# A change to a kernel

A Trainium2 kernel in Tile for eight cores. Each change is traced through the code before it is run; then its result is given, and at the end why.

## The inputs

From the reference program:

~~~python
kernel_name = 'mk_prb_d1_jaxref_r8_554655'
~~~

The reference program's inputs, by name, type and shape, before any split over the cores:

~~~text
L0_attn_hidden_states: bfloat16 [4, 512, 256]
L0_attn_Wi: bfloat16 [256, 256]
L0_attn_Wf: bfloat16 [256, 256]
L0_attn_Wg: bfloat16 [256, 256]
L0_attn_Wo: bfloat16 [256, 256]
L0_attn_gnorm_w: bfloat16 [256]
L0_ffn_w_router: bfloat16 [256, 128]
L0_ffn_w_gate: bfloat16 [256, 1024]
L0_ffn_w_up: bfloat16 [256, 1024]
L0_ffn_w_down: bfloat16 [128, 256]
L0_ffn_amplitudes: bfloat16 [128, 8, 2]
L0_ffn_expert_scale: bfloat16 [128]
L0_ffn_shared_w_gate: bfloat16 [256, 256]
L0_ffn_shared_w_up: bfloat16 [256, 256]
L0_ffn_shared_w_down: bfloat16 [256, 256]
~~~

## The kernel

This version passes the check below.

~~~python
from concourse import mybir, bass
from concourse.masks import make_identity
from concourse.replica_groups import logical_to_physical_core_id, get_dma_mask_from_physical, CoreAddress
F32 = mybir.dt.float32
BF = mybir.dt.bfloat16
ACT = mybir.ActivationFunctionType
OP = mybir.AluOpType
ET = mybir.EngineType
MARK = -float(2 ** 100)
def input_shard_spec():
    return {"L0_attn_hidden_states": (("core_a", "core_b"), "hbm", None)}
def route(arm, frm, to):
    base = arm.logical - arm.logical % 8
    src = logical_to_physical_core_id(base + frm, arm.node_id_4)
    dst = logical_to_physical_core_id(base + to, arm.node_id_4)
    a = CoreAddress.from_physical(dst)
    return a.pnc, a.rid, get_dma_mask_from_physical(src, dst)
def kernel(tc, ins, outs):
    nc = tc.nc
    x_d = ins["L0_attn_hidden_states"]
    out = outs[0]
    H, E, K, I = 256, 128, 8, 128
    V, A, P, G = nc.vector, nc.scalar, nc.tensor, nc.gpsimd
    with (
        tc.sbuf_pool(name="sb", bufs=1) as sb,
        tc.psum_pool(name="pm", bufs=1) as pm,
        tc.manual_schedule(engines={ET.PE, ET.DVE, ET.Activation, ET.Pool, ET.SP}),
    ):
        def T(name, shape, dt=BF):
            return sb.tile(shape, dt, name=name)
        def PS(bank, shape, dt=F32):
            return pm.tile(shape, dt, name="mm", offset=bank * 2048)
        carry = T("carry", [128, 2])
        every = [T(f"every{j}", [128, 8, H]) for j in range(2)]
        x = T("x", [128, 2, H])
        wr = T("wr", [128, 2, E])
        wf = T("wf", [128, 2, H])
        wi = T("wi", [128, 2, H])
        wg = T("wg", [128, 2, H])
        wo = T("wo", [128, 2, H])
        gn = T("gn", [128, 2])
        amp = T("amp", [128, K, 2])
        esc = T("esc", [128, 1])
        wgate = T("wgate", [128, 2, K * I])
        wup = T("wup", [128, 2, K * I])
        wdn = T("wdn", [128, H])
        sg = T("sg", [128, 2, 2 * I])
        su = T("su", [128, 2, 2 * I])
        sd = T("sd", [128, 2, H])
        def kp(ap):
            return ap.rearrange("(c p) n -> p c n", p=128)
        for j in range(2):
            nc.sync.dma_start(out=x[:, j, :], in_=x_d[0, j * 128:(j + 1) * 128, :])
        nc.sync.dma_start(out=wr[:], in_=kp(ins["L0_ffn_w_router"][:, :]))
        nc.sync.dma_start(out=wf[:], in_=kp(ins["L0_attn_Wf"][:, :]))
        nc.sync.dma_start(out=wi[:], in_=kp(ins["L0_attn_Wi"][:, :]))
        nc.sync.dma_start(out=wg[:], in_=kp(ins["L0_attn_Wg"][:, :]))
        nc.sync.dma_start(out=wo[:], in_=kp(ins["L0_attn_Wo"][:, :]))
        for n in range(2):
            s = slice(n * 512, (n + 1) * 512)
            nc.sync.dma_start(out=wgate[:, :, s], in_=kp(ins["L0_ffn_w_gate"][:, s]))
            nc.sync.dma_start(out=wup[:, :, s], in_=kp(ins["L0_ffn_w_up"][:, s]))
            if n == 0:
                nc.sync.dma_start(out=esc[:], in_=ins["L0_ffn_expert_scale"][:].rearrange("(p o) -> p o", o=1))
        nc.sync.dma_start(out=sg[:], in_=kp(ins["L0_ffn_shared_w_gate"][:, :]))
        nc.sync.dma_start(out=su[:], in_=kp(ins["L0_ffn_shared_w_up"][:, :]))
        nc.sync.dma_start(out=sd[:], in_=kp(ins["L0_ffn_shared_w_down"][:, :]))
        nc.sync.dma_start(out=wdn[:], in_=ins["L0_ffn_w_down"][:, :])
        ident = T("ident", [128, 128])
        ones = T("ones", [128, 128])
        mhalf = T("mhalf", [128, 2], F32)
        warm = T("warm", [128, 1], F32)
        zc = T("zc", [128, 2, E + 4], F32)
        o = T("o", [128, 2, 256])
        V.memset(ones[:], 1.0)
        V.memset(warm[:], 0.0)
        V.memset(mhalf[:], -0.5)
        V.memset(zc[:, :, E:], 3.0e38)
        V.memset(o[:, :, 255:256], 0.0)
        make_identity(nc, ident[:])
        A.activation(out=warm[:], in_=warm[:], func=ACT.Exp)
        wps = PS(0, [128, 128])
        def dummy(n):
            for _ in range(n):
                P.matmul(wps[:], lhsT=ones[:], rhs=ones[:], start=True, stop=True)
        dummy(18)
        with tc.collective(
            replica_groups=[list(range(8))],
            shared_outs=[carry[:], every[0][:, 1:8, :], every[1][:, 1:8, :]],
            sems=7,
        ) as cc:
            G.dma_start(out=gn[:], in_=ins["L0_attn_gnorm_w"][:].rearrange("(c p) -> p c", p=128))
            G.dma_start(out=amp[:], in_=ins["L0_ffn_amplitudes"][:, :, :])
            pid = V.partition_id()
            par = pid % 2
            st = T("st", [128, 2, 6], F32)
            mv = T("mv", [128, 2, 2], F32)
            vare = T("vare", [128, 2], F32)
            rstd = T("rstd", [128, 2], F32)
            negm = T("negm", [128, 2], F32)
            xn = T("xn", [128, 2, H])
            xT = T("xT", [128, 2, 256])
            xnT = T("xnT", [128, 2, 256])
            sbc = T("sbc", [128, E], F32)
            rep = T("rep", [128, 2, E + 4], F32)
            top = T("top", [128, 2, 8], F32)
            nb = T("nb", [128, 2], F32)
            zs = T("zs", [128, 2], F32)
            ws = T("ws", [128, 2], F32)
            ex = T("ex", [128, 2, E], F32)
            wsel = T("wsel", [128, 2, E])
            den = T("den", [128, 2], F32)
            rden = T("rden", [128, 2], F32)
            V.bn_stats(out=st[:, 0, :], in_=x[:, 0, :])
            V.bn_aggr(out=mv[:, 0, :], in_=st[:, 0, :])
            V.bn_stats(out=st[:, 1, :], in_=x[:, 1, :])
            V.tensor_scalar(out=vare[:, 0:1], in0=mv[:, 0, 1:2], scalar1=1e-5, scalar2=None, op0=OP.add)
            V.bn_aggr(out=mv[:, 1, :], in_=st[:, 1, :])
            V.tensor_scalar(out=negm[:, 0:1], in0=mv[:, 0, 0:1], scalar1=-1.0, scalar2=None, op0=OP.mult)
            V.tensor_scalar(out=vare[:, 1:2], in0=mv[:, 1, 1:2], scalar1=1e-5, scalar2=None, op0=OP.add)
            V.tensor_scalar(out=negm[:, 1:2], in0=mv[:, 1, 0:1], scalar1=-1.0, scalar2=None, op0=OP.mult)
            for j in range(2):
                G.tensor_tensor(out=rstd[:, j:j + 1], in0=vare[:, j:j + 1], in1=mhalf[:, 0:1], op=OP.pow)
            gnf = T("gnf", [128, 2], F32)
            G.tensor_scalar(out=gnf[:], in0=gn[:], scalar1=-0.25, scalar2=1.0, op0=OP.mult, op1=OP.mult)
            def wtrans(w, nm, bank):
                wT = T(nm, [128, 2, H])
                p = PS(bank, [128, 2, H], BF)
                for c in range(2):
                    for r in range(2):
                        P.transpose(p[:, c, r * 128:(r + 1) * 128], w[:, r, c * 128:(c + 1) * 128], ident[:])
                return wT, p
            def xn_tile(j, bank):
                p = PS(bank, [128, 2, 128], BF)
                V.tensor_scalar(out=xn[:, j, :], in0=x[:, j, :], scalar1=negm[:, j:j + 1], scalar2=rstd[:, j:j + 1], op0=OP.add, op1=OP.mult)
                for c in range(2):
                    P.transpose(p[:, c, :], xn[:, j, c * 128:(c + 1) * 128], ident[:])
                return p
            xtp = [PS(1 + k, [128, 2, 128], BF) for k in range(2)]
            for j in range(2):
                for c in range(2):
                    P.transpose(xtp[j][:, c, :], x[:, j, c * 128:(c + 1) * 128], ident[:])
                A.copy(out=xT[:, :, j * 128:(j + 1) * 128], in_=xtp[j][:])
            dummy(2)
            sp = PS(3, [128, E])
            for c in range(2):
                P.matmul(sp[:], lhsT=ones[:], rhs=wr[:, c, :], start=c == 0, stop=c == 1)
            A.copy(out=sbc[:], in_=sp[:])
            zp = PS(4, [128, 2, E])
            for j in range(2):
                for c in range(2):
                    P.matmul(zp[:, j, :], lhsT=xT[:, c, j * 128:(j + 1) * 128], rhs=wr[:, c, :], start=c == 0, stop=c == 1)
            wfT, wfp = wtrans(wf, "wfT", 5)
            A.copy(out=wfT[:], in_=wfp[:])
            xnp0 = xn_tile(0, 6)
            V.scalar_tensor_tensor(out=zc[:, 0, 0:E], in0=sbc[:], scalar=negm[:, 0:1], in1=zp[:, 0, :], op0=OP.mult, op1=OP.add)
            wiT, wip = wtrans(wi, "wiT", 7)
            A.copy(out=wiT[:], in_=wip[:])
            xnp1 = xn_tile(1, 1)
            V.tensor_copy(out=xnT[:, :, 0:128], in_=xnp0[:])
            V.scalar_tensor_tensor(out=zc[:, 1, 0:E], in0=sbc[:], scalar=negm[:, 1:2], in1=zp[:, 1, :], op0=OP.mult, op1=OP.add)
            V.tensor_copy(out=xnT[:, :, 128:256], in_=xnp1[:])
            wgT, wgp = wtrans(wg, "wgT", 2)
            A.copy(out=wgT[:], in_=wgp[:])
            woT, wop = wtrans(wo, "woT", 3)
            for j in range(2):
                V.max(out=top[:, j, :], in_=zc[:, j, :])
            V.match_replace(out=rep[:, 0, :], in_to_replace=top[:, 0, :], in_values=zc[:, 0, :], imm_value=MARK)
            V.scalar_tensor_tensor(out=nb[:], in0=top[:, :, 4], scalar=-1.0, in1=rstd[:], op0=OP.mult, op1=OP.mult)
            V.match_replace(out=rep[:, 1, :], in_to_replace=top[:, 1, :], in_values=zc[:, 1, :], imm_value=MARK)
            for c in range(2):
                V.tensor_scalar(out=woT[:, c, :], in0=wop[:, c, :], scalar1=gnf[:, c:c + 1], scalar2=None, op0=OP.mult)
            tt = [T(f"tt{m}", [128, 2, 256], F32) for m in range(2)]
            gt = T("gt", [128, 2, 256], F32)
            si = T("si", [128, 2, 256], F32)
            nv = T("nv", [128, 2, 256], F32)
            o2 = T("o2", [128, 2, 256])
            ut = T("ut", [128, 2, 256])
            sgg = T("sgg", [128, 2, 256])
            def proj_half(p, q, wT, m):
                for c in range(2):
                    P.matmul(p[:, q, :], lhsT=wT[:, c, m * 128:(m + 1) * 128], rhs=xnT[:, c, :], start=c == 0, stop=c == 1)
            fi = [PS(4 + k, [128, 2, 256]) for k in range(2)]
            for m in range(2):
                proj_half(fi[m], 0, wfT, m)
                proj_half(fi[m], 1, wiT, m)
            sq = T("sq", [128, K, 2], F32)
            pp = T("pp", [128, K], F32)
            ps4 = T("ps4", [128, 4], F32)
            ps2 = T("ps2", [128, 2], F32)
            ps1 = T("ps1", [128, 1], F32)
            pr = T("pr", [128, 1], F32)
            mixf = T("mixf", [128, K], F32)
            mix = T("mix", [128, K])
            G.tensor_tensor(out=sq[:], in0=amp[:], in1=amp[:], op=OP.mult)
            G.tensor_tensor(out=pp[:], in0=sq[:, :, 0], in1=sq[:, :, 1], op=OP.add)
            G.tensor_tensor(out=ps4[:], in0=pp[:, 0:4], in1=pp[:, 4:8], op=OP.add)
            G.tensor_tensor(out=ps2[:], in0=ps4[:, 0:2], in1=ps4[:, 2:4], op=OP.add)
            G.tensor_tensor(out=ps1[:], in0=ps2[:, 0:1], in1=ps2[:, 1:2], op=OP.add)
            G.tensor_scalar(out=ps1[:], in0=ps1[:], scalar1=1e-8, scalar2=1.0, op0=OP.add, op1=OP.mult)
            def gates(m):
                A.activation(out=tt[m][:], in_=fi[m][:], func=ACT.Tanh, scale=0.5)
                G.tensor_scalar(out=gt[:, m, :], in0=tt[m][:, 0, :], scalar1=0.5, scalar2=0.5, op0=OP.mult, op1=OP.add)
                V.scalar_tensor_tensor(out=si[:, m, :], in0=tt[m][:, 1, :], scalar=1.0, in1=fi[m][:, 1, :], op0=OP.add, op1=OP.mult)
                V.scalar_tensor_tensor(out=nv[:, m, :], in0=tt[m][:, 0, :], scalar=1.0, in1=si[:, m, :], op0=OP.subtract, op1=OP.mult)
            gates(0)
            gates(1)
            V.reciprocal(out=pr[:], in_=ps1[:])
            G.tensor_tensor(out=mixf[:], in0=pp[:], in1=esc[:].to_broadcast([128, K]), op=OP.mult)
            G.tensor_scalar(out=mix[:], in0=mixf[:], scalar1=pr[:, 0:1], scalar2=1.0, op0=OP.mult, op1=OP.mult)
            for j in range(2):
                A.activation(out=ex[:, j, :], in_=zc[:, j, 0:E], func=ACT.Exp, scale=rstd[:, j:j + 1], bias=nb[:, j:j + 1], accum_out=zs[:, j:j + 1])
            for j in range(2):
                V.scalar_tensor_tensor(out=wsel[:, j, :], in0=rep[:, j, 0:E], scalar=MARK, in1=ex[:, j, :], op0=OP.is_equal, op1=OP.mult, accum_out=ws[:, j:j + 1])
            A.activation(out=warm[:], in_=warm[:], func=ACT.Silu)
            with tc.If(par == 0):
                for m in range(2):
                    V.tensor_tensor_scan(out=o[:, m, :], data0=gt[:, m, :], data1=nv[:, m, :], initial=0.0, op0=OP.mult, op1=OP.add)
            V.scalar_tensor_tensor(out=den[:], in0=zs[:], scalar=1e-8, in1=ws[:], op0=OP.mult, op1=OP.add)
            V.reciprocal(out=rden[:], in_=den[:])
            for arm in tc.SwitchCoreId([ET.Pool], n=128):
                r = arm.logical % 8
                if r % 2 == 0:
                    pnc, rid, mask = route(arm, r, r + 1)
                    for m in range(2):
                        cc.remote_dma(carry[:, m:m + 1], o[:, m, 255:256], remote_sem=cc.sems[m], pid=pnc, routing_id=rid, dma_engine_mask=mask)
                else:
                    for m in range(2):
                        cc.wait_inc(cc.sems[m], bin(route(arm, r - 1, r)[2]).count("1"), acquire=[carry[:, m:m + 1]])
            def gate_up(j, n, bg, bu):
                tj = slice(j * 128, (j + 1) * 128)
                s = slice(n * 512, (n + 1) * 512)
                g, u = PS(bg, [128, 512]), PS(bu, [128, 512])
                for c in range(2):
                    P.matmul(g[:], lhsT=xnT[:, c, tj], rhs=wgate[:, c, s], start=c == 0, stop=c == 1)
                for c in range(2):
                    P.matmul(u[:], lhsT=xnT[:, c, tj], rhs=wup[:, c, s], start=c == 0, stop=c == 1)
                return g, u
            def mm_gu(p, w, j, n):
                for c in range(2):
                    P.matmul(p[:], lhsT=xnT[:, c, j * 128:(j + 1) * 128], rhs=w[:, c, n * 512:(n + 1) * 512], start=c == 0, stop=c == 1)
            def act(nm, g):
                sgt = T("sgt" + nm, [128, 512])
                A.activation(out=sgt[:], in_=g[:], func=ACT.Silu)
                return sgt
            def mul(nm, sgt, u):
                bas = T("bas" + nm, [128, 4, 128])
                V.tensor_tensor(out=bas[:].rearrange("p a b -> p (a b)"), in0=sgt[:], in1=u[:], op=OP.mult)
                return bas
            def mul_c(nm, sgt, u, j):
                bas = T("bas" + nm, [128, 4, 128])
                for k in range(4):
                    V.scalar_tensor_tensor(out=bas[:, k, :], in0=u[:, k * 128:(k + 1) * 128], scalar=cj[:, j, 4 + k:5 + k],
                                           in1=sgt[:, k * 128:(k + 1) * 128], op0=OP.mult, op1=OP.mult)
                return bas
            tjs = [slice(j * 128, (j + 1) * 128) for j in range(2)]
            rs = T("rs", [128, 2], F32)
            rse = T("rse", [128, 2], F32)
            mT = T("mT", [128, 2, 128])
            shg = T("shg", [128, 2, 256])
            hT = T("hT", [128, 2, 256])
            apx = T("apx", [128, 2, H], F32)
            ub1 = T("ub1", [128, 512])
            wselT = T("wselT", [128, 2, 128])
            cj = T("cj", [128, 2, K], F32)
            diag = {}
            def mk_diag(j, n):
                diag[j, n] = T(f"diag{j}{n}", [128, 4, 128])
                G.affine_select(out=diag[j, n][:], in_=cj[:, j, n * 4:n * 4 + 4].unsqueeze(2).to_broadcast([128, 4, 128]),
                                compare_op=OP.is_equal, fill=0.0, base=0, pattern=[[0, 4], [-1, 128]], channel_multiplier=1)
            g00, u00 = gate_up(0, 0, 0, 1)
            g01, u01 = gate_up(0, 1, 6, 7)
            gp = PS(2, [128, 2, 256])
            for m in range(2):
                proj_half(gp, m, wgT, m)
            g10, u10 = PS(4, [128, 512]), PS(5, [128, 512])
            mm_gu(g10, wgate, 1, 0)
            wtp = PS(3, [128, 2, 128], BF)
            for j in range(2):
                P.transpose(wtp[:, j, :], wsel[:, j, :], ident[:])
            A.copy(out=wselT[:], in_=wtp[:])
            mm_gu(u10, wup, 1, 0)
            cp = PS(3, [128, 2, K])
            for j in range(2):
                P.matmul(cp[:, j, :], lhsT=wselT[:, j, :], rhs=mix[:], start=True, stop=True)
            V.tensor_tensor(out=cj[:], in0=cp[:], in1=rden[:].unsqueeze(2).to_broadcast([128, 2, K]), op=OP.mult)
            for j, n in ((0, 0), (0, 1), (1, 0)):
                mk_diag(j, n)
            sgt00 = act("00", g00)
            sgt01 = act("01", g01)
            bas00 = mul("00", sgt00, u00)
            A.activation(out=sgg[:], in_=gp[:], func=ACT.Silu)
            sgt10 = act("10", g10)
            g11, u11 = PS(0, [128, 512]), PS(6, [128, 512])
            mm_gu(g11, wgate, 1, 1)
            hg, hu = PS(3, [128, 2, 256]), PS(2, [128, 2, 256])
            for m in range(2):
                proj_half(hg, m, sg, m)
            A.activation(out=shg[:], in_=hg[:], func=ACT.Silu)
            with tc.If(par == 1):
                init = T("init", [128, 2], F32)
                V.tensor_copy(out=init[:], in_=carry[:])
                for m in range(2):
                    V.tensor_tensor_scan(out=o[:, m, :], data0=gt[:, m, :], data1=nv[:, m, :], initial=init[:, m:m + 1], op0=OP.mult, op1=OP.add)
            for c in range(2):
                A.activation(out=o2[:, c, :], in_=o[:, c, :], func=ACT.Square)
            for j in range(2):
                G.tensor_tensor(out=ut[:, :, tjs[j]], in0=o[:, :, tjs[j]], in1=sgg[:, :, tjs[j]], op=OP.mult)
            mm_gu(u11, wup, 1, 1)
            for m in range(2):
                proj_half(hu, m, su, m)
            sgt11 = act("11", g11)
            A.copy(out=ub1[:], in_=u11[:])
            bas01 = mul("01", sgt01, u01)
            mps = [PS(1, [128, 128]), PS(6, [128, 128])]
            fs = [PS(4, [128, H]), PS(0, [128, H])]
            rp = PS(3, [128, 2])
            aps = PS(7, [128, 2, H])
            def combo(j, n, b):
                for k in range(4):
                    P.matmul(mps[j][:], lhsT=b[:, k, :], rhs=diag[j, n][:, k, :], start=(n == 0 and k == 0), stop=(n == 1 and k == 3))
            def p_ap(j):
                for c in range(2):
                    P.matmul(aps[:, j, :], lhsT=ut[:, c, tjs[j]], rhs=woT[:, c, :], start=c == 0, stop=c == 1)
            def p_sd(j, last):
                for c in range(2):
                    P.matmul(fs[j][:], lhsT=hT[:, c, tjs[j]], rhs=sd[:, c, :], start=False, stop=last and c == 1)
            def h_mul(j):
                V.tensor_tensor(out=hT[:, :, tjs[j]], in0=shg[:, :, tjs[j]], in1=hu[:, :, tjs[j]], op=OP.mult)
            P.matmul(fs[0][:], lhsT=ident[:], rhs=x[:, 0, :], start=True, stop=False)
            combo(0, 0, bas00)
            for j in range(2):
                for c in range(2):
                    P.matmul(rp[:, j:j + 1], lhsT=o2[:, c, tjs[j]], rhs=ones[:, 0:1], start=c == 0, stop=c == 1)
            V.tensor_scalar(out=rse[:], in0=rp[:], scalar1=0.0625 / H, scalar2=1e-5, op0=OP.mult, op1=OP.add)
            G.tensor_tensor(out=rs[:], in0=rse[:], in1=mhalf[:], op=OP.pow)
            mk_diag(1, 1)
            combo(0, 1, bas01)
            A.copy(out=mT[:, 0, :], in_=mps[0][:])
            h_mul(0)
            p_ap(0)
            p_ap(1)
            p_sd(0, False)
            P.matmul(fs[1][:], lhsT=ident[:], rhs=x[:, 1, :], start=True, stop=False)
            P.matmul(fs[0][:], lhsT=mT[:, 0, :], rhs=wdn[:], start=False, stop=True)
            for j in range(2):
                A.activation(out=apx[:, j, :], in_=aps[:, j, :], func=ACT.Copy, scale=rs[:, j:j + 1])
            bas10 = mul("10", sgt10, u10)
            bas11 = mul("11", sgt11, ub1)
            h_mul(1)
            combo(1, 0, bas10)
            combo(1, 1, bas11)
            A.copy(out=mT[:, 1, :], in_=mps[1][:])
            p_sd(1, False)
            P.matmul(fs[1][:], lhsT=mT[:, 1, :], rhs=wdn[:], start=False, stop=True)
            fins = [every[j][:, 0, :] for j in range(2)]
            for j in range(2):
                V.tensor_tensor(out=fins[j], in0=apx[:, j, :], in1=fs[j][:], op=OP.add)
            def tot(arm, ranks):
                return sum(bin(route(arm, q, 0)[2]).count("1") for q in ranks)
            pieces = ((0, (0, 1)), (0, (2, 3, 4, 5)), (0, (6, 7)), (1, (0, 1, 2, 3)), (1, (4, 5, 6, 7)))
            for arm in tc.SwitchCoreId([ET.Pool], n=128):
                r = arm.logical % 8
                if r:
                    for j in range(2):
                        g = [p[0] == j and r in p[1] for p in pieces].index(True)
                        pnc, rid, mask = route(arm, r, 0)
                        cc.remote_dma(every[j][:, r, :], fins[j], remote_sem=cc.sems[2 + g], pid=pnc, routing_id=rid, dma_engine_mask=mask)
                else:
                    for g, (j, q) in enumerate(pieces):
                        lo = max(q[0], 1)
                        cc.wait_inc(cc.sems[2 + g], tot(arm, [p for p in q if p]), acquire=[every[j][:, lo:q[-1] + 1, :]])
        o_v = out[:, :, :].flatten().rearrange("(r j p h) -> j p r h", j=2, p=128, h=H)
        spid = nc.sync.partition_id()
        with tc.If(spid == 0):
            for j, q in pieces:
                s = slice(q[0], q[-1] + 1)
                nc.sync.dma_start(out=o_v[j, :, s, :], in_=every[j][:, s, :])
~~~

## The check

Each version is built for the chip and then run in the instruction-level simulator with its race detector on. The run must end, and the outputs must be finite and agree with the reference within bounds. A version can fail by a data race, a semaphore race, a deadlock, NaN or inf, wrong values, a read of memory that it has not written, or a refusal by the build. The simulator fills memory that was never written with NaN and refuses most reads of bytes that still belong to an earlier tile. Tile gives a tile its slot at its first write; tiles of one tag take their slots in the order in which the code first writes them, while other ready work may be reordered; a deadlock over slots is found when the kernel is built.

## Change 1, to the kernel above

~~~diff
--- before.py
+++ after.py
@@ -269,10 +269,10 @@
                 G.affine_select(out=diag[j, n][:], in_=cj[:, j, n * 4:n * 4 + 4].unsqueeze(2).to_broadcast([128, 4, 128]),
                                 compare_op=OP.is_equal, fill=0.0, base=0, pattern=[[0, 4], [-1, 128]], channel_multiplier=1)
             g00, u00 = gate_up(0, 0, 0, 1)
-            g01, u01 = gate_up(0, 1, 6, 7)
             gp = PS(2, [128, 2, 256])
             for m in range(2):
                 proj_half(gp, m, wgT, m)
+            g01, u01 = gate_up(0, 1, 6, 7)
             g10, u10 = PS(4, [128, 512]), PS(5, [128, 512])
             mm_gu(g10, wgate, 1, 0)
             wtp = PS(3, [128, 2, 128], BF)
@@ -284,7 +284,7 @@
             for j in range(2):
                 P.matmul(cp[:, j, :], lhsT=wselT[:, j, :], rhs=mix[:], start=True, stop=True)
             V.tensor_tensor(out=cj[:], in0=cp[:], in1=rden[:].unsqueeze(2).to_broadcast([128, 2, K]), op=OP.mult)
-            for j, n in ((0, 0), (0, 1), (1, 0)):
+            for j, n in ((0, 0), (0, 1), (1, 0), (1, 1)):
                 mk_diag(j, n)
             sgt00 = act("00", g00)
             sgt01 = act("01", g01)
@@ -304,8 +304,7 @@
                     V.tensor_tensor_scan(out=o[:, m, :], data0=gt[:, m, :], data1=nv[:, m, :], initial=init[:, m:m + 1], op0=OP.mult, op1=OP.add)
             for c in range(2):
                 A.activation(out=o2[:, c, :], in_=o[:, c, :], func=ACT.Square)
-            for j in range(2):
-                G.tensor_tensor(out=ut[:, :, tjs[j]], in0=o[:, :, tjs[j]], in1=sgg[:, :, tjs[j]], op=OP.mult)
+            V.tensor_tensor(out=ut[:, :, tjs[0]], in0=o[:, :, tjs[0]], in1=sgg[:, :, tjs[0]], op=OP.mult)
             mm_gu(u11, wup, 1, 1)
             for m in range(2):
                 proj_half(hu, m, su, m)
@@ -334,28 +333,28 @@
                     P.matmul(rp[:, j:j + 1], lhsT=o2[:, c, tjs[j]], rhs=ones[:, 0:1], start=c == 0, stop=c == 1)
             V.tensor_scalar(out=rse[:], in0=rp[:], scalar1=0.0625 / H, scalar2=1e-5, op0=OP.mult, op1=OP.add)
             G.tensor_tensor(out=rs[:], in0=rse[:], in1=mhalf[:], op=OP.pow)
-            mk_diag(1, 1)
+            G.tensor_tensor(out=ut[:, :, tjs[1]], in0=o[:, :, tjs[1]], in1=sgg[:, :, tjs[1]], op=OP.mult)
             combo(0, 1, bas01)
             A.copy(out=mT[:, 0, :], in_=mps[0][:])
             h_mul(0)
             p_ap(0)
-            p_ap(1)
             p_sd(0, False)
+            P.matmul(fs[0][:], lhsT=mT[:, 0, :], rhs=wdn[:], start=False, stop=True)
             P.matmul(fs[1][:], lhsT=ident[:], rhs=x[:, 1, :], start=True, stop=False)
-            P.matmul(fs[0][:], lhsT=mT[:, 0, :], rhs=wdn[:], start=False, stop=True)
             for j in range(2):
                 A.activation(out=apx[:, j, :], in_=aps[:, j, :], func=ACT.Copy, scale=rs[:, j:j + 1])
             bas10 = mul("10", sgt10, u10)
             bas11 = mul("11", sgt11, ub1)
+            fins = [every[j][:, 0, :] for j in range(2)]
+            V.tensor_tensor(out=fins[0], in0=apx[:, 0, :], in1=fs[0][:], op=OP.add)
             h_mul(1)
             combo(1, 0, bas10)
+            p_ap(1)
             combo(1, 1, bas11)
             A.copy(out=mT[:, 1, :], in_=mps[1][:])
             p_sd(1, False)
             P.matmul(fs[1][:], lhsT=mT[:, 1, :], rhs=wdn[:], start=False, stop=True)
-            fins = [every[j][:, 0, :] for j in range(2)]
-            for j in range(2):
-                V.tensor_tensor(out=fins[j], in0=apx[:, j, :], in1=fs[j][:], op=OP.add)
+            V.tensor_tensor(out=fins[1], in0=apx[:, 1, :], in1=fs[1][:], op=OP.add)
             def tot(arm, ranks):
                 return sum(bin(route(arm, q, 0)[2]).count("1") for q in ranks)
             pieces = ((0, (0, 1)), (0, (2, 3, 4, 5)), (0, (6, 7)), (1, (0, 1, 2, 3)), (1, (4, 5, 6, 7)))
~~~

### Trace

1. The hunks in order:
 - Hunk 1: PE writes `gp` (bank 2) before `g01`/`u01` (banks 6, 7).
 - Hunk 2: `mk_diag(1, 1)` joins the Pool loop that makes the first three diagonals.
 - Hunk 3: the `ut` product for columns 0:128 moves from Pool to Vector; the product for 128:256 leaves this place.
 - Hunk 4: `mk_diag(1, 1)` leaves its late place and the second `ut` product (Pool) takes it. `p_ap(1)` moves from directly after `p_ap(0)` to after `combo(1, 0, bas10)`. The closing matmul of `fs[0]` (bank 4) precedes the opening of `fs[1]` (bank 0). `fins[0]` is added before `h_mul(1)`, and `fins[1]` stays last. The `apx` loop over both j stays where it was.

2. Hunk 1. Does `gp` lack an input or a free bank when issued earlier? Bank 2 last held `wgp`, read by `A.copy(out=wgT[:], in_=wgp[:])`, and `gp` needs `wgT` anyway. Banks 6 and 7 held `xnp0` and `wip`, both read by earlier copies (`xnT[:, :, 0:128]`, `wiT`). Nothing that frees bank 2, 6 or 7 comes later in the text, so no wait points forward. Closed.

3. Hunk 2. `diag[1, 1]` reads `cj[:, 1, 4:8]`. The Vector product `V.tensor_tensor(out=cj[:], in0=cp[:], ...)` writes all [128, 2, 8] directly above the loop. `combo(1, 1, bas11)` is its only reader, and it comes later. The key exists before use, and each diagonal has its own tile name. Closed.

4. Hunk 3. Operands on Vector: `o`, `sgg` and `ut` are bf16 SBUF tiles at partition 0 with the same [128, 2, 128] view, so one quadrant and no PSUM. `sgg` is written by the Silu of `gp` earlier. `o` comes from the scan under `par == 0`, or the second scan under `par == 1`, and both precede it in text. Column 255 is sent by remote DMA on even cores, and this only reads `o`. `p_ap(0)` takes `ut[:, c, 0:128]`, which is now written. Closed.

5. The second `ut` product on Pool reads the same SBUF tiles after `rs` and writes `ut[:, :, 128:256]`. Its only reader is `p_ap(1)`, now later still. Closed.

6. Accumulation around `fs`: `fs[0]` opens with `start=True` in bank 4, takes `p_sd(0, False)`, then `mT[:, 0, :]` with `stop=True`; `fs[1]` lives in bank 0. The swap puts no second start in bank 4. `mT[:, 0, :]` is copied right after `combo(0, 1, bas01)`. `fins[0]` reads a closed `fs[0]`. Closed.

7. `p_ap(1)` and its reader. `aps = PS(7, [128, 2, H])` fp32: 2 × 256 × 4 = 2048 bytes, all of bank 7. j=0 is bytes 0–1023, j=1 bytes 1024–2047. Text order is now:
 - `p_ap(0)` writes bytes 0–1023;
 - `for j in range(2): A.activation(out=apx[:, j, :], in_=aps[:, j, :], func=ACT.Copy, scale=rs[:, j:j + 1])`;
 - `bas10`, `bas11`, `fins[0]`, `h_mul(1)`, `combo(1, 0, bas10)`;
 - `p_ap(1)` writes bytes 1024–2047.

 For j=0 the activation follows its writer. For j=1, who wrote bytes 1024–2047 under the name `aps`? Only `p_ap(1)` writes them, and it stands after the read. Dependencies follow traced order, so the activation gets no wait on `p_ap(1)`; instead `p_ap(1)` must wait for the activation (write after read).

8. Could `p_ap(0)` cover those bytes? Its output is `aps[:, 0, :]`, 256 columns. Its `start` clears bits over the whole bank, but by the Trainium skill on PSUM it clears bits, not data, and the unwritten columns keep their old data. That old data is `u01`, which filled bank 7 with 512 columns and was consumed by `bas01`. So the second activation reads bytes left by an earlier tile.

9. Does another line rescue it? `apx[:, 1, :]` is written nowhere else, and `fins[1]` uses it at the end. Engine timing does not help either, since the PE write is held behind the ScalarE read. The accesses are thus ordered, not a race, and no circular wait arises: the activation has `rs` and bank 7, and `p_ap(1)` follows.

10. The remaining order: `fins` is defined before its first use, and the remote DMA in the final switch still follows both sums. `combo(1, 0)` to `combo(1, 1)` accumulates in bank 6 while `p_ap(1)` starts in bank 7, a different zero region. Closed.

11. Forecast: one fault, met on every schedule. ScalarE reads `aps[:, 1, :]` before that half is written, in bytes still holding `u01`, and the simulator refuses such a read. Were it let through, `fins[1]` would have wrong values, but that is later.

Verdict before the run: it reads memory that it has not written, or goes out of bounds (chance of passing: 3 in 100).

### Result

The version read memory that it had not written, or went out of bounds.

~~~text
concourse.bass_interp.WorkerFailure: Worker process crashed during simulation: 3 (exit code 1), 4 (exit code 1)
Worker 3 raised RuntimeError: Attempt to read data for psum tensor mm_679 (id: 32) accessed memory that's potentially conflicting with
- mm_606 (line 32, id: 18)
(The other workers' errors are in this exception's `raised`, and on stderr.)
~~~

## Trying a fix

Steps 7 and 8 found this fault. Counting the `PS` calls from 1, id 32 (`mm_679`) is `aps` and id 18 (`mm_606`) is `u01`; line 32 is the return in `PS`. The `j=1` activation has to follow `p_ap(1)`; only that read moves.

~~~diff
--- before.py
+++ after.py
@@ -342,6 +342,5 @@
             P.matmul(fs[0][:], lhsT=mT[:, 0, :], rhs=wdn[:], start=False, stop=True)
             P.matmul(fs[1][:], lhsT=ident[:], rhs=x[:, 1, :], start=True, stop=False)
-            for j in range(2):
-                A.activation(out=apx[:, j, :], in_=aps[:, j, :], func=ACT.Copy, scale=rs[:, j:j + 1])
+            A.activation(out=apx[:, 0, :], in_=aps[:, 0, :], func=ACT.Copy, scale=rs[:, 0:1])
             bas10 = mul("10", sgt10, u10)
             bas11 = mul("11", sgt11, ub1)
@@ -351,4 +350,5 @@
             combo(1, 0, bas10)
             p_ap(1)
+            A.activation(out=apx[:, 1, :], in_=aps[:, 1, :], func=ACT.Copy, scale=rs[:, 1:2])
             combo(1, 1, bas11)
             A.copy(out=mT[:, 1, :], in_=mps[1][:])
~~~

Each half of `aps` is now read after its own writer, and `apx[:, 1, :]` is ready before `fins[1]`. The new risk is a circular wait: ScalarE now waits for `p_ap(1)` before it copies `mT[:, 1, :]`. But `p_ap(1)` needs only `ut`, `woT` and the `j=0` read of bank 7, all earlier, and its start clears bits while the first group is closed. A fault hidden elsewhere in the reordering is the remaining doubt. Chance of passing: 91 in 100.

The patched version passed the check.

The pass confirms the cause: with the `j=1` read behind `p_ap(1)`, the refusal is gone and the values agree. The patch cures the fault and keeps every move of the change; it was not run on a chip. It gives up the early `j=1` activation, which on ScalarE now stands directly before the copy of `mT[:, 1, :]`. That copy came after `p_ap(1)` before the patch too, because it reads what `combo(1, 1, bas11)` writes, and PE runs that combo after `p_ap(1)`. Placing the activation after that copy, before `fins[1]`, should also mend it (not run). No run tested any hunk alone.

## Why change 1 failed

A read traced before its writer cannot wait for it. In the passing kernel both `p_ap` calls preceded the `apx` loop.

The rule on another tile's bytes comes from the check and the message. A chip would be harmed too (not run): ScalarE would scale old `u01` values into `apx[:, 1, :]`, and `fins[1]` uses them. The Trainium skill on PSUM says `first_mm` clears bits, not data.

The trace in hindsight. The forecast was right. Step 7 decided it by asking who had written the `j=1` half of `aps` at the read, and step 8 named the earlier owner. Step 9 rightly separates this from a race. The remark in step 11 on wrong values is not run.

To carry over. When a producer call is moved later, as `p_ap(1)` was, check every reader of each half of its tile, including trips of a loop that handles both halves, and see that each read still stands after its own writer.
